# A change to a kernel

A Trainium2 kernel in raw Bass. Each change is traced through the code before it is run; then its result is given, and at the end why.

## The inputs

From the reference program:

~~~python
kernel_name = 'mk_seq_postln_d1_jaxref_r8_14a54f'
~~~

The reference program's inputs, by name, type and shape:

~~~text
L0_attn_hidden_states: float32 [2, 512, 512]
L0_attn_Wq: float32 [512, 4096]
L0_attn_Wk: float32 [512, 1024]
L0_attn_Wv: float32 [512, 1024]
L0_attn_Wo: float32 [4096, 512]
L0_ffn_W_base: float32 [512, 512]
L0_ffn_b_base: float32 [512]
L0_ffn_W_router: float32 [8, 512]
L0_ffn_b_router: float32 [8]
L0_ffn_lora_A: float32 [8, 512, 16]
L0_ffn_lora_B: float32 [8, 16, 512]
~~~

## The kernel

This version passes the check below. Parts that the changes do not touch are left out, as marked.

~~~python
import numpy as np
import concourse.bass as bass
from concourse import mybir
from contextlib import ExitStack
G, B, NI, HG, C = 8, 2, 4, 4, 4
# ... lines 6 to 12 stand in the diff
    if r == 0:
        return p, 4 + i
    if p < 3:
        return {(1, 3): (p + 1, 0), (2, 3): (p + 1, 1), (3, 1): (p + 1, 2), (3, 3): (p + 1, 3)}.get((r, i))
def v_slot(p, tt):
    return (8 * p + tt) % NV
def loads(u, i):
# ... lines 20 to 39 stand in the diff
    for c in range(C):
        yield ("x", 0, c)
    for h in range(HG):
        yield ("wq", 0, h)
    for k in range(2):
        yield ("wv", 0, k)
    yield ("warm",)
    yield ("K", 0)
    yield ("x", 1, 0)
    yield ("x", 1, 1)
    yield ("Q", 0, 0)
# ... lines 51 to 123 stand in the diff
            yield fill[3]
            yield ("PV", t, 3)
            yield ("ln1", i + 1)
            yield ("st1", i + 2)
            yield ("base", i, 0, C)
# ... lines 129 to 172 stand in the diff
    for h in range(HG):
        yield ("W", NT - 1, h)
    yield ("ln1", 6)
    yield ("st1", 7)
    yield ("R", 4)
    yield ("zt", 5)
    yield ("sp", 4)
    yield ("F", 3)
# ... lines 181 to 211 left out
def on_dve(name, key):
# ... lines 213 to 220 left out
    return name == "wo" and key[0] == 0 and key[1] % 2 == 0
class Seen:
    def __init__(self, engine):
        self.engine, self.most = engine, {}
    def wait_ge(self, sem, n):
        if self.most.get(sem.name, 0) < n:
# ... lines 227 to 239 stand in the diff
        wv = [sb("wv_hi", [128, 1024], f32r), sb("wv_lo", [128, 1024], f32r)]
        wo = [sb("wo_hi", [128, NWO, 512], f32r), sb("wo_lo", [128, NWO, 512], f32r)]
        kTs = sb("kT", [128, 2, 512], f32r)
        kT = [kTs[:, 0, :], kTs[:, 1, :]]
# ... lines 244 to 250 stand in the diff
        mask = sb("mask", [128, 512])
# ... lines 252 to 258 stand in the diff
        ones8 = sb("ones8", [128, 8])
        mhalf = sb("mhalf", [128, 1])
        st = sb("st", [128, 8, 6])
        mv = sb("mv", [128, 8, 2])
# ... lines 263 to 283 stand in the diff
            "ht": ["ht", "hwT_hi", "hwT_lo"],
            "consts": ["mask0", "ident0", "mask", "ident", "mhalf", "ones8", "ik"],
        }
        number, sems, unit = {}, {}, {}
        def count(kind, *key, by=1):
            if kind not in sems:
                sems[kind], number[kind], unit[kind] = ctx.enter_context(nc.semaphore(f"s_{kind}")), {}, by
            number[kind][key] = len(number[kind]) + 1
        def done(kind, *key):
            return sems[kind], number[kind][key] * unit[kind]
        pieces = {}
        for name, *key in order:
            if name in PIECES:
                n = pieces[(name, *key)] = len(pieces)
                count(f"raw{n % NRAW}", n, by=16)
                count("hi", name, *key)
                count("lo_dve" if on_dve(name, tuple(key)) else "lo_pool", name, *key)
            elif name in ("S", "S0"):
                for m in range(1 + (name == "S0")):
                    count("S", key[0], key[1] + m)
                    count("max", key[0], key[1] + m)
# ... lines 305 to 314 stand in the diff
                        count(kind, key[0])
                else:
                    count("PVj", *key)
            elif name == "W":
                if key[1] == HG - 1:
                    count("W", key[0])
                    count("y", key[0])
            elif name == "base":
# ... lines 323 to 336 left out
            elif name == "rows":
                count("rows", by=16)
                count("bb", by=16)
                count("br", by=16)
            else:
                for kind in signals.get(name, ()):
                    count(kind, *key)
        def piece_done(name, *key):
# ... lines 345 to 351 stand in the diff
        def give(kind, step, *event):
            free[kind].append((place[step], event))
        pt_slot, turned = {}, []
        for step in order:
            name, *key = step
            if name in ("K", "Q", "Vp"):
                take("A", *step)
                give("A", step, {"K": "kT_lo", "Q": "qT_lo", "Vp": "v_lo"}[name], *key)
            elif name == "S":
                take("S", *step)
                give("S", step, "max", *key)
# ... lines 363 to 374 stand in the diff
                if key[1] == key[0] % NI:
                    give("A", ("PV", key[0]), "oT_lo", key[0])
            elif name == "W":
                if key[1] == 0:
                    take("A", "W", key[0])
                if key[1] == HG - 1:
                    give("A", ("W", key[0]), "y", key[0])
            elif name == "base":
# ... lines 383 to 411 left out
        def halves(name, key):
            if name == "x":
                return [t[:, key[1], key[0] * 512:(key[0] + 1) * 512] for t in xT]
            if name == "wk":
                return [t[:, :] for t in wk]
            if name == "wq":
                return [t[:, key[1], :] for t in wq]
            if name == "wv":
                return [t[:, key[1] * 512:(key[1] + 1) * 512] for t in wv]
            if name == "wo":
                return [t[:, (HG * key[0] + key[1]) % NWO, :] for t in wo]
# ... lines 423 to 433 stand in the diff
        @block.sync
        def _(eng):
            sp_ = Seen(eng)
            for name, *key in order:
                key = tuple(key)
                if name in PIECES:
                    n = pieces[(name, *key)]
                    if n >= NRAW:
                        sp_.wait_ge(*piece_done(*list(pieces)[n - NRAW]))
                    eng.dma_start(raw_of(name, key, True), source(name, key)).then_inc(sems[f"raw{n % NRAW}"], 16)
                elif name == "rows":
# ... lines 445 to 450 stand in the diff
                    eng.dma_start(out_d[k * 128:(k + 1) * 128, :], y[:, k, :]).then_inc(sems["out"], 16)
            eng.wait_ge(sems["out"], 16 * 8)
        @block.gpsimd
        def _(eng):
            pool = Seen(eng)
            for name, *key in order:
                key = tuple(key)
                if name == "consts":
                    eng.memset(mask[:, :], 0.0).then_inc(sems["mask0"], 1)
                    eng.memset(ident[:, :], 0.0).then_inc(sems["ident0"], 1)
                    pool.wait_ge(*done("mask0"))
                    eng.affine_select(out=mask[:, 384:512], in_=mask[:, 384:512], compare_op=ALU.is_ge, fill=-BIG,
                                      base=0, pattern=[[-1, 128]], channel_multiplier=1).then_inc(sems["mask"], 1)
                    pool.wait_ge(*done("ident0"))
                    eng.affine_select(out=ident[:, :], in_=ident[:, :], compare_op=ALU.not_equal, fill=1.0,
                                      base=0, pattern=[[-1, 128]], channel_multiplier=1).then_inc(sems["ident"], 1)
                    eng.memset(mhalf[:, :], -0.5).then_inc(sems["mhalf"], 1)
                    eng.memset(ones8[:, :], 1.0).then_inc(sems["ones8"], 1)
                    for m in range(8):
                        made = eng.memset(ik[:, m:m + 1], 1.0 / (m + 1))
                    made.then_inc(sems["ik"], 1)
                elif name in PIECES and not on_dve(name, key):
                    hi, lo = halves(name, key)
# ... lines 474 to 486 stand in the diff
                    pool.wait_ge(*done("st1_mv", k))
                    eng.tensor_scalar(vs[:, n:n + 1], mv[:, n, 1:2], EPS, None, ALU.add).then_inc(sems["st1_var"], 1)
                    pool.wait_ge(*done("st1_var", k))
                    pool.wait_ge(*done("mhalf"))
                    eng.tensor_tensor(out=rstd[:, n:n + 1], in0=vs[:, n:n + 1], in1=mhalf[:, :],
                                      op=ALU.pow).then_inc(sems["st1"], 1)
                elif name == "zt":
                    k, = key
                    pool.wait_ge(*done("bb"))
                    pool.wait_ge(*done("zt", k))
                    eng.tensor_tensor(out=y[:, k, :], in0=y[:, k, :], in1=bb[:, :], op=ALU.add).then_inc(sems["zb"], 1)
                elif name == "st2" or name == "F" and key[0] < 5:
# ... lines 499 to 505 left out
                    if k < 7:
                        pool.wait_ge(*done("st2", k))
                        eng.tensor_scalar(nmr[:, n:n + 1], mv[:, 4 + n, 0:1], -1.0, rstd[:, 4 + n:5 + n], ALU.mult,
                                          ALU.mult).then_inc(sems["nmr"], 1)
        @block.scalar
        def _(eng):
            act = Seen(eng)
            for name, *key in order:
                key = tuple(key)
                if name in PIECES:
                    n = pieces[(name, *key)]
                    hi, lo = halves(name, key)
                    act.wait_ge(*done(f"raw{n % NRAW}", n))
                    if name == "wk" and key[0]:
# ... lines 520 to 533 stand in the diff
                elif name == "K":
                    u, = key
                    act.wait_ge(*done("K", u))
                    if u:
                        act.wait_ge(*done("S", 4 * u - 1, HG - 1))
                    eng.activation(kT[0], psum("K", u)[:, :], ACT.Copy).then_inc(sems["kT_hi"], 1)
                elif name == "Q":
                    u, h = key
                    act.wait_ge(*done("Q", u, h))
                    if u:
                        act.wait_ge(*done("S", 4 * u - 1, h))
                    eng.activation(qT[0][:, h, :], psum("Q", u, h)[:, :], ACT.Copy).then_inc(sems["qT_hi"], 1)
                elif name == "Vp":
                    p, tt = key
                    act.wait_ge(*done("Vp", p, tt))
                    old = 8 * p + tt - NV
                    if old >= 0:
                        act.wait_ge(*done("PV", 4 * (2 * (2 * (old // 8) + 1) + old % 8 // 4) + 3))
                    eng.activation(v[0][:, v_slot(p, tt), :], psum("Vp", p, tt)[:, 0:256], ACT.Copy).then_inc(sems["v_hi"], 1)
                elif name == "exp":
                    t, h = key
# ... lines 555 to 586 stand in the diff
                    k, = key
                    act.wait_ge(*done("ht", k))
                    if k >= 2:
                        act.wait_ge(*done("F", k - 2))
                    eng.activation(hwT[0][:, k % 2, :], psum("ht", k)[:, 0:128], ACT.Copy).then_inc(sems["hwT_hi"], 1)
                elif name == "fin" and key[0] < 7:
# ... lines 593 to 595 left out
                    eng.activation(y[:, k, :], y[:, k, :], ACT.Identity, bias=nmr[:, n:n + 1],
                                   scale=rstd[:, 4 + n:5 + n]).then_inc(sems["ln2_act"], 1)
        @block.vector
        def _(eng):
            dve = Seen(eng)
            for name, *key in order:
                key = tuple(key)
                if name in PIECES and on_dve(name, key):
                    hi, lo = halves(name, key)
                    dve.wait_ge(*done("hi", name, *key))
                    eng.tensor_tensor(out=lo, in0=raw_of(name, key), in1=hi.bitcast(f32),
                                      op=ALU.subtract).then_inc(sems["lo_dve"], 1)
                elif name == "K":
                    dve.wait_ge(*done("kT_hi", *key))
                    eng.tensor_tensor(out=kT[1], in0=psum("K", *key)[:, :], in1=kT[0].bitcast(f32),
                                      op=ALU.subtract).then_inc(sems["kT_lo"], 1)
                elif name == "Q":
                    u, h = key
                    dve.wait_ge(*done("qT_hi", u, h))
                    eng.tensor_tensor(out=qT[1][:, h, :], in0=psum("Q", u, h)[:, :], in1=qT[0][:, h, :].bitcast(f32),
                                      op=ALU.subtract).then_inc(sems["qT_lo"], 1)
                elif name == "Vp":
                    s = v_slot(*key)
                    dve.wait_ge(*done("v_hi", *key))
                    eng.tensor_tensor(out=v[1][:, s, :], in0=psum("Vp", *key)[:, 0:256], in1=v[0][:, s, :].bitcast(f32),
                                      op=ALU.subtract).then_inc(sems["v_lo"], 1)
                elif name == "S":
                    t, h = key
# ... lines 624 to 673 stand in the diff
                    g, b = divmod(u, B)
                    k = 4 * b + i
                    dve.wait_ge(*(done("y", t - 8) if g else done("rows")))
                    dve.wait_ge(*done("W", t))
                    eng.tensor_tensor(out=y[:, k, :], in0=psum("W", t)[:, :], in1=y[:, k, :], op=ALU.add).then_inc(sems["y"], 1)
                elif name == "st1":
# ... lines 680 to 685 left out
                elif name == "ln1":
                    k, = key
                    n = k % 4
                    dve.wait_ge(*done("st1", k))
                    eng.tensor_scalar(y[:, k, :], y[:, k, :], mv[:, n, 0:1], rstd[:, n:n + 1], ALU.subtract,
                                      ALU.mult).then_inc(sems["ln1"], 1)
# ... lines 692 to 698 stand in the diff
                    q = k % 2
                    lg, so, cu, fk, w8 = (sp[:, q, 8 * m:8 * m + 8] for m in range(5))
                    tau = sp[:, q, 40:41]
                    dve.wait_ge(*done("ra_half", k))
                    eng.tensor_tensor(out=rl[:, q, :], in0=psum("R", k)[:, 0:136], in1=rl[:, q, :],
# ... lines 704 to 706 left out
                    eng.tensor_tensor(out=lg, in0=rl[:, q, 0:8], in1=br[:, :], op=ALU.add).then_inc(sems["sp0"], 1)
# ... lines 708 to 711 left out
                    eng.tensor_tensor_scan(cu, ones8[:, :], so, -1.0, ALU.mult, ALU.add).then_inc(sems["sp2"], 1)
# ... lines 713 to 717 left out
                    eng.tensor_scalar(w8, lg, tau, 0.0, ALU.subtract, ALU.max).then_inc(sems["sp4"], 1)
                    dve.wait_ge(*done("sp4", k))
                    eng.tensor_tensor(
# ... lines 721 to 723 left out
                        op=ALU.mult).then_inc(sems["hw"], 1)
                elif name == "ht":
                    q = key[0] % 2
                    dve.wait_ge(*done("hwT_hi", *key))
                    eng.tensor_tensor(out=hwT[1][:, q, :], in0=psum("ht", *key)[:, 0:128], in1=hwT[0][:, q, :].bitcast(f32),
                                      op=ALU.subtract).then_inc(sems["hwT_lo"], 1)
                elif name == "fin" and key[0] == 7:
                    dve.wait_ge(*done("st2", 7))
                    eng.tensor_scalar(y[:, 7, :], y[:, 7, :], mv[:, 7, 0:1], rstd[:, 7:8], ALU.subtract,
                                      ALU.mult).then_inc(sems["ln2_dve"], 1)
                if name == "F":
                    k, = key
                    dve.wait_ge(*done("zb", k))
                    dve.wait_ge(*done("F", k))
                    eng.tensor_tensor(out=y[:, k, :], in0=psum("base", k)[:, :], in1=y[:, k, :],
                                      op=ALU.add).then_inc(sems["y2"], 1)
# ... lines 740 to 745 left out
                    eng.bn_aggr(mv[:, n, :], st[:, n, :]).then_inc(sems["st2_mv"], 1)
        @block.tensor
        def _(eng):
            pe = Seen(eng)
            half3 = ((0, 0), (0, 1), (1, 0))
# ... lines 751 to 757 stand in the diff
                    pe.wait_ge(*done("ident"))
                    for n in range(6):
                        eng.matmul(bank[4][:, 0:128], ident[:, :], ident[:, :], start=True, stop=True)
                elif name == "K":
                    u, = key
                    g, b = divmod(u, B)
                    out = psum("K", u)[:, :]
                    xs = [[t[:, c, b * 512:(b + 1) * 512] for t in xT] for c in range(C)]
                    pe.wait_ge(*piece_done("wk", g))
                    for c in range(C):
                        pe.wait_ge(*done("hi", "x", b, c))
                        for w in range(2):
                            eng.matmul(out, wk[w][:, c * 128:(c + 1) * 128], xs[c][0], start=c == 0 and w == 0, stop=False)
                    for c in range(C):
                        pe.wait_ge(*piece_done("x", b, c))
                        made = eng.matmul(out, wk[0][:, c * 128:(c + 1) * 128], xs[c][1], start=False, stop=c == C - 1)
                    made.then_inc(sems["K"], 1)
                elif name == "Q":
# ... lines 776 to 778 left out
                    pe.wait_ge(*piece_done("wq", g, h))
                    for c in range(C):
                        pe.wait_ge(*piece_done("x", b, c))
                        for w, x in half3:
                            made = eng.matmul(out, wq[w][:, h, c * 128:(c + 1) * 128], xT[x][:, c, b * 512:(b + 1) * 512],
                                              start=c == 0 and w + x == 0, stop=c == C - 1 and w == 1)
                    made.then_inc(sems["Q"], 1)
                elif name == "Vp":
                    p, tt = key
                    out = psum("Vp", p, tt)[:, 0:256]
                    for k in range(2):
                        pe.wait_ge(*piece_done("wv", p, k))
                    for c in range(C):
                        pe.wait_ge(*piece_done("x", tt // 4, c))
                        for x, w in half3:
                            made = eng.matmul(out, xT[x][:, c, tt * 128:(tt + 1) * 128], wv[w][:, c * 256:(c + 1) * 256],
                                              start=c == 0 and w + x == 0, stop=c == C - 1 and x == 1)
                    made.then_inc(sems["Vp"], 1)
                elif name == "S":
# ... lines 798 to 803 left out
                    for q, k in half3:
                        made = eng.matmul(out, qT[q][:, h, i * 128:(i + 1) * 128], kT[k][:, 0:w], start=q + k == 0, stop=q == 1)
                    made.then_inc(sems["S"], 1)
                elif name == "S0":
                    t, h = key
                    u = t // NI
                    o = psum("S0", t, h)[:, :].rearrange("p (h s n) -> p h s n", h=2, s=2)
                    pe.wait_ge(*done("kT_lo", u))
                    for m in range(2):
                        pe.wait_ge(*done("qT_lo", u, h + m))
# ... lines 814 to 827 stand in the diff
                    g, b = divmod(u, B)
# ... lines 829 to 834 stand in the diff
                                          stop=j == i and a == 1)
                    made.then_inc(sems["PV" if j == i else "PVj"], 1)
                elif name == "W":
                    t, h = key
                    g = t // NI // B
                    s = (HG * g + h) % NWO
                    pe.wait_ge(*piece_done("wo", g, h))
                    pe.wait_ge(*done("oT_lo", t))
                    for a, w in half3:
                        made = eng.matmul(psum("W", t)[:, :], oT[a][:, t % 2, h * 128:(h + 1) * 128], wo[w][:, s, :],
                                          start=h == 0 and a + w == 0, stop=h == HG - 1 and a == 1)
                    if h == HG - 1:
                        made.then_inc(sems["W"], 1)
                elif name == "zt":
                    k, = key
                    out = psum("zt", k)
                    pe.wait_ge(*done("ln1", k))
                    for c in range(C):
                        made = eng.transpose(out[:, c * 128:(c + 1) * 128], y[:, k, c * 128:(c + 1) * 128], ident[:, :])
                    made.then_inc(sems["zt"], 1)
                elif name == "base":
                    k, c0, c1 = key
                    pe.wait_ge(*done("zT_lo", k))
# ... lines 858 to 864 stand in the diff
                elif name == "R":
                    k, = key
                    out = psum("R", k)[:, 0:272].rearrange("p (a n) -> p a n", a=2)
                    pe.wait_ge(*piece_done("wra"))
# ... lines 869 to 875 stand in the diff
                    k, = key
                    pe.wait_ge(*done("hw", k))
                    eng.transpose(psum("ht", k)[:, 0:128], hw[:, k % 2, :], ident[:, :]).then_inc(sems["ht"], 1)
                elif name == "F":
                    k, = key
                    pe.wait_ge(*piece_done("lb"))
                    pe.wait_ge(*done("hwT_lo", k))
                    for h, w in half3:
                        made = eng.matmul(psum("base", k)[:, :], hwT[h][:, k % 2, :], lb[w], start=False, stop=h == 1)
                    made.then_inc(sems["F"], 1)
def kernel(L0_attn_hidden_states, L0_attn_Wq, L0_attn_Wk, L0_attn_Wv, L0_attn_Wo, L0_ffn_W_base, L0_ffn_b_base,
# ... lines 887 to 901 left out
    args = [nc.dram_tensor(f"in_{n}", a.shape, mybir.dt.from_np(a.dtype), kind="ExternalInput").ap()
            for n, a in arrays.items()]
    args.append(nc.dram_tensor("out", (1024, 512), mybir.dt.float32, kind="ExternalOutput").ap())
# ... lines 905 to 907 left out
~~~

## The check

Each version is built for the chip and then run in the instruction-level simulator with its race detector on. The run must end, and the outputs must be finite and agree with the reference within bounds. A version can fail by a data race, a semaphore race, a deadlock, NaN or inf, wrong values, a read of memory that it has not written, or a refusal by the build. The simulator fills memory that was never written with NaN and refuses most reads of bytes that still belong to an earlier tile. The race detector takes semaphore waits and drains, with what follows from them, as order. Queue order serves between TensorE's matmuls and transposes, except in the row-tile case below; on another engine it does not order a compute instruction's write after an earlier compute instruction's read, whatever the distance. It also counts as data races, when nothing orders them, two engines on one PSUM bank and 32-partition quadrant, reads included; two matmuls from different row tiles of one tiling mode into one bank and quadrant; and two Pool instructions in which different Q7 cores both read or both write the same 16 partitions, the cores being counted from each operand's start partition. A wait on an engine's compute instruction covers its earlier compute instructions. Most reads of SBUF or PSUM bytes last written under another tensor's name are refused, padding included.

## Change 1, to the kernel above

~~~diff
--- before.py
+++ after.py
@@ -6,7 +6,8 @@
 NU, NT = G * B, G * B * NI
 SCALE = 128.0 ** -0.5
 EPS = 1e-5
-NRAW, NWO, NV, NPT = 6, 6, 12, 4
+NRAW, NWO, NV, NPT = 4, 4, 12, 4
+TWO15 = 32768.0
 BIG = 3.0e38
 def v_tile(u, i):
     p, r = divmod(u, 4)
@@ -20,20 +21,49 @@
     g, b = divmod(u, B)
     out = []
     if b == 0 and i == 0 and g:
-        out += [("wo", g, 2), ("wo", g, 3)]
+        out += [("wo", g, h) for h in range(HG)]
     if g == G - 1:
         if b == 0:
-            out += {0: [("wra",)], 3: [("lb",)]}.get(i, [("wb", 2 * i - 2), ("wb", 2 * i - 1)])
+            out += {0: [("wra",)], 1: [("wb", 0), ("wb", 1)], 3: [("lb",), ("wb", 2), ("wb", 3)]}.get(i, [])
         return out
-    if b == 0:
-        if i in (1, 2):
-            out += [("wo", g + 1, i - 1)]
-    else:
-        out += {0: [("wk", g + 1), ("wq", g + 1, 0)], 1: [("wq", g + 1, 1), ("wq", g + 1, 2)],
-                2: [("wq", g + 1, 3)]}.get(i, [])
+    if b == 0 and i == 3:
+        out += [("wk", g + 1), ("wq", g + 1, 0)]
+    if b == 1:
+        out += {0: [("wq", g + 1, 1), ("wq", g + 1, 2)], 1: [("wq", g + 1, 3)]}.get(i, [])
         if u % 4 == 1 and i < 2 and u // 4 < 3:
             out += [("wv", u // 4 + 1, i)]
     return out
+def ahead(t, others):
+    if t >= NT:
+        yield from others
+        return
+    others = list(others)
+    if t % NI == 0:
+        yield ("S0", t, 0)
+        yield ("exp", t, 0)
+        yield ("exp", t, 1)
+        yield from others[0:1]
+        yield ("S0", t, 2)
+        yield ("norm", t, 0)
+        yield ("exp", t, 2)
+        yield ("exp", t, 3)
+        yield from others[1:2]
+        yield ("rest", t, 0)
+        others = others[2:]
+    else:
+        for h in range(HG):
+            yield ("S", t, h)
+            if h == 2:
+                yield ("norm", t, 0)
+            if h == 3:
+                yield ("rest", t, 0)
+            yield ("exp", t, h)
+            yield from others[0:1]
+            others = others[1:]
+    yield ("norm", t, 1)
+    yield from others[0:2]
+    yield ("rest", t, 1)
+    yield from others[2:]
 def plan():
     yield ("consts",)
     yield ("wk", 0)
@@ -51,73 +81,71 @@
     yield ("x", 1, 2)
     yield ("x", 1, 3)
     yield ("Q", 0, 1)
-    yield ("wo", 0, 0)
     yield ("Q", 0, 2)
-    yield ("wo", 0, 1)
     yield ("S0", 0, 0)
     yield ("exp", 0, 0)
     yield ("exp", 0, 1)
     yield ("Q", 0, 3)
-    yield ("wo", 0, 2)
-    yield ("wo", 0, 3)
+    yield ("norm", 0, 0)
     yield ("Vp", 0, 0)
+    yield ("rest", 0, 0)
     yield ("S0", 0, 2)
     yield ("exp", 0, 2)
     yield ("exp", 0, 3)
-    yield ("norm", 0)
+    yield ("wo", 0, 0)
+    yield ("wo", 0, 1)
     yield ("Vp", 0, 1)
-    yield ("Vp", 0, 2)
+    yield ("norm", 0, 1)
+    yield ("rest", 0, 1)
+    yield from ahead(1, [("Vp", 0, 2), ("wo", 0, 2), ("Vp", 0, 3), ("wo", 0, 3)])
     yield ("rows",)
+    yield ("cast", 0, 0)
     for t in range(NT):
         u, i = divmod(t, NI)
         late = u == NU - 1
         tv = v_tile(u, i)
-        fill = [("W", t - 1, h) for h in range(HG)] if t else [("Vp", 0, 3)]
-        if i == NI - 1 and u + 1 < NU:
+        fill = [("W", t - 1, h) for h in range(HG)] if t else []
+        for j in range(2, i + 1):
+            yield ("cast", t, j)
+        if i == 2 and u + 1 < NU:
             yield ("K", u + 1)
-            yield ("T", t, 0)
-            yield ("T", t, 1)
-            if u == NU - 2:
+            yield ("PV", t, 0)
+            yield ("Q", u + 1, 0)
+            yield ("PV", t, 1)
+            yield ("Q", u + 1, 1)
+            yield ("PV", t, 2)
+            yield ("Q", u + 1, 2)
+            yield fill.pop(0)
+            yield ("Q", u + 1, 3)
+            yield fill.pop(0)
+            yield from ahead(t + 2, fill)
+        elif not late:
+            yield from ahead(t + 2, [("PV", t, j) for j in range(i + 1)] + fill)
+            if u == NU - 2 and i == 3:
                 yield ("st1", 0)
                 yield ("st1", 1)
-            yield ("Q", u + 1, 0)
-            yield ("PV", t, 0)
-            yield ("T", t, 2)
-            yield ("PV", t, 1)
-            yield ("Q", u + 1, 1)
-            yield ("T", t, 3)
-            yield ("PV", t, 2)
-            yield ("Q", u + 1, 2)
-            yield ("PV", t, 3)
-            if u == NU - 2:
                 yield ("ln1", 0)
-            yield ("Q", u + 1, 3)
-            if tv:
-                yield fill.pop(0)
-            yield ("S0", t + 1, 0)
-            yield ("exp", t + 1, 0)
-            yield ("exp", t + 1, 1)
-            yield fill.pop(0)
-            yield ("S0", t + 1, 2)
-            yield ("exp", t + 1, 2)
-            yield ("exp", t + 1, 3)
-            yield ("norm", t + 1)
-            if tv:
-                yield ("Vp", *tv)
-            if u == NU - 2:
-                yield fill.pop(0)
                 yield ("zt", 0)
-            yield from fill
-        elif t == NT - 1:
-            yield ("T", t, 0)
+        elif i < 3:
+            pv = [("PV", t, j) for j in range(i + 1)]
+            if i:
+                fill.insert(2, ("F", i - 1))
+            yield from ahead(t + 2, pv[0:1] + fill[0:2] + pv[1:] + fill[2:])
+            yield ("R", i)
+            yield ("ln1", i + 1)
+            yield ("sp", i)
+            yield ("st1", i + 2)
+            yield ("base", i, 0, C)
+            yield ("zt", i + 1)
+            if i:
+                yield ("fin", i - 1)
+            yield ("ht", i)
+        else:
             yield from fill[0:2]
-            yield ("T", t, 1)
             yield ("F", i - 1)
-            yield ("T", t, 2)
             yield ("PV", t, 0)
             yield ("R", i)
             yield ("sp", i)
-            yield ("T", t, 3)
             yield ("PV", t, 1)
             yield fill[2]
             yield ("PV", t, 2)
@@ -129,44 +157,11 @@
             yield ("zt", i + 1)
             yield ("fin", i - 1)
             yield ("ht", i)
-        else:
-            yield ("S", t + 1, 0)
-            yield ("T", t, 0)
-            if late and i:
-                yield fill.pop(0)
-            if i >= 1:
-                yield ("T", t, 1)
-            yield ("exp", t + 1, 0)
-            yield ("S", t + 1, 1)
-            yield fill.pop(0)
-            if late and i:
-                yield ("F", i - 1)
-            if i >= 2:
-                yield ("T", t, 2)
-            yield ("exp", t + 1, 1)
-            yield ("S", t + 1, 2)
-            yield ("exp", t + 1, 2)
-            yield ("S", t + 1, 3)
-            yield ("exp", t + 1, 3)
-            yield ("norm", t + 1)
-            for j in range(i + 1):
-                if j and fill:
-                    yield fill.pop(0)
-                yield ("PV", t, j)
-                if late and j == min(1, i):
-                    yield ("R", i)
-                    yield ("ln1", i + 1)
-                    yield ("sp", i)
-            if tv:
-                yield ("Vp", *tv)
-            yield from fill
-            if late:
-                yield ("st1", i + 2)
-                yield ("base", i, 0, C)
-                yield ("zt", i + 1)
-                if i:
-                    yield ("fin", i - 1)
-                yield ("ht", i)
+        if t + 1 < NT:
+            for j in range(min(2, (t + 1) % NI + 1)):
+                yield ("cast", t + 1, j)
+        if tv:
+            yield ("Vp", *tv)
         yield from loads(u, i)
     yield ("ln1", 5)
     yield ("st1", 6)
@@ -227,13 +222,13 @@
             self.engine.wait_ge(sem, n)
             self.most[sem.name] = n
 def post_ln_block(nc, xT_d, x_d, wq_d, wk_d, wv_d, wo_d, wb_d, wra_d, lb_d, bb_d, br_d, out_d):
-    f32, f32r = mybir.dt.float32, mybir.dt.float32r
+    f32, f32r, f16 = mybir.dt.float32, mybir.dt.float32r, mybir.dt.float16
     ALU, ACT = mybir.AluOpType, mybir.ActivationFunctionType
     ctx = ExitStack()
     with ctx:
         def sb(name, shape, dt=f32):
             return ctx.enter_context(nc.sbuf_tensor(name, shape, dt))
-        raw = sb("raw", [128, NRAW, 544])
+        raw = sb("raw", [128, NRAW * 512 + 32])
         xT = [sb("xT_hi", [128, C, 1024], f32r), sb("xT_lo", [128, C, 1024], f32r)]
         wq = [sb("wq_hi", [128, HG, 512], f32r), sb("wq_lo", [128, HG, 512], f32r)]
         wk = [sb("wk_hi", [128, 512], f32r), sb("wk_lo", [128, 512], f32r)]
@@ -244,7 +239,9 @@
         qT = [sb("qT_hi", [128, HG, 512], f32r), sb("qT_lo", [128, HG, 512], f32r)]
         vs_ = sb("v", [128, 2, NV, 256], f32r)
         v = [vs_[:, 0, :, :], vs_[:, 1, :, :]]
-        pr = sb("pr", [128, 8, 512])
+        pr = sb("pr", [128, HG, 512])
+        p16 = sb("p16", [128, 2, 2048], f16)
+        pT16 = sb("pT16", [128, 4, 2048], f16)
         pT = [sb("pT_hi", [128, NPT, 512], f32r), sb("pT_lo", [128, NPT, 512], f32r)]
         oT = [sb("oT_hi", [128, 2, 512], f32r), sb("oT_lo", [128, 2, 512], f32r)]
         y = sb("y", [128, 8, 512])
@@ -252,7 +249,7 @@
         ident = sb("ident", [128, 128])
         mx = sb("mx", [128, 8])
         rs = sb("rs", [128, 8])
-        ri = sb("ri", [128, 8])
+        ri = sb("ri", [128, 2, 8])
         bb = sb("bb", [128, 512])
         br = sb("br", [128, 8])
         ik = sb("ik", [128, 8])
@@ -263,21 +260,21 @@
         vs = sb("vs", [128, 8])
         rstd = sb("rstd", [128, 8])
         nmr = sb("nmr", [128, 4])
-        sp = sb("sp", [128, 2, 64])
-        hw = sb("hw", [128, 2, 128])
-        rl = sb("rl", [128, 2, 136])
         hwT = [sb("hwT_hi", [128, 2, 128], f32r), sb("hwT_lo", [128, 2, 128], f32r)]
         bank = [ctx.enter_context(nc.psum_tensor(f"bank{n}", [128, 512], f32)) for n in range(8)]
         zT = wq
         wb = [[x[:, c * 512:(c + 1) * 512] for x in wv] for c in range(2)]
-        wb += [[x[:, s, :] for x in wo] for s in (2, 3)]
+        wb += [[x[:, s, :] for x in wq] for s in (2, 3)]
+        sp = raw[:, 0:128].rearrange("p (q n) -> p q n", q=2)
+        hw = raw[:, 512:768].rearrange("p (q n) -> p q n", q=2)
+        rl = raw[:, 768:1040].rearrange("p (q n) -> p q n", q=2)
         wras = vs_[:, :, 8:11, :].rearrange("p s a n -> p s (a n)")[:, :, 0:544]
         wra = [wras[:, 0, :], wras[:, 1, :]]
         lb = [x[:, :] for x in wk]
         order = list(plan())
         signals = {
             "K": ["K", "kT_hi", "kT_lo"], "Q": ["Q", "qT_hi", "qT_lo"], "Vp": ["Vp", "v_hi", "v_lo"],
-            "T": ["T", "pT_hi", "pT_lo"], "exp": ["exp"], "rows": ["rows", "biases"],
+            "cast": ["pT_hi", "pT_lo"], "exp": ["exp"], "rows": ["rows", "biases"],
             "st1": ["st1_bn", "st1_mv", "st1_var", "st1"], "ln1": ["ln1"], "zt": ["zt", "zT_hi", "zT_lo", "zb"],
             "R": ["R"], "base": ["base"],
             "sp": ["ra_half", "ra", "sp0", "sp1", "sp2", "sp3", "sp4", "hw"],
@@ -305,10 +302,13 @@
                 if name == "S0":
                     count("masked", *key)
             elif name == "norm":
+                count("ri0", *key)
                 count("ri", *key)
-                count("p0", *key)
-                for h in range(1, HG):
-                    count("p", key[0], h)
+                for h in range(2):
+                    count("p_hi", key[0], 2 * key[1] + h)
+            elif name == "rest":
+                count("p_lo", *key)
+                count(f"turned{key[1]}", key[0], by=16)
             elif name == "PV":
                 if key[1] == key[0] % NI:
                     for kind in ("PV", "oT_hi", "oT_lo"):
@@ -345,7 +345,7 @@
             return done("lo_dve" if on_dve(name, key) else "lo_pool", name, *key)
         def pv_done(t, j):
             return done("PV", t) if j == t % NI else done("PVj", t, j)
-        free = {"S": [(n, None) for n in (0, 1, 2)], "T": [(n, None) for n in (3, 4)], "A": [(n, None) for n in (5, 6, 7)]}
+        free = {"S": [(n, None) for n in (0, 1, 2)], "A": [(n, None) for n in (3, 4, 5, 6, 7)]}
         place, freed = {}, {}
         def take(kind, *step):
             place[step], freed[step] = free[kind].pop(0)
@@ -363,12 +363,12 @@
             elif name == "S0":
                 take("S", *step)
                 give("S", step, "max", key[0], key[1] + 1)
-            elif name in ("T", "zt"):
-                take("T", *step)
-                give("T", step, "pT_lo" if name == "T" else "zT_lo", *key)
-                if name == "T":
-                    pt_slot[tuple(key)] = len(turned)
-                    turned.append(tuple(key))
+            elif name == "zt":
+                take("S", *step)
+                give("S", step, "zT_lo", *key)
+            elif name == "cast":
+                pt_slot[tuple(key)] = len(turned)
+                turned.append(tuple(key))
             elif name == "PV":
                 if key[1] == 0:
                     take("A", "PV", key[0])
@@ -423,11 +423,19 @@
             return wra if name == "wra" else wb[key[0]] if name == "wb" else lb
         def raw_of(name, key, blocks=False):
             cols = 544 if name == "wra" else 512
-            r = raw[:, pieces[(name, *key)] % NRAW, 0:cols]
+            at = 512 * (3 if name == "wra" else pieces[(name, *key)] % NRAW)
+            r = raw[:, at:at + cols]
             parts = {"wk": C, "wq": C, "wv": 2, "wra": C}.get(name)
             return r.rearrange("p (c n) -> p c n", c=parts) if parts and blocks else r
-        def probs(t, h):
-            return pr[:, 4 * (t % 2) + h, :]
+        def halves_of_probs(t, h):
+            w = 128 * (t % NI + 1)
+            both = p16[:, h // 2, 0:4 * w].rearrange("p (s h n) -> p s h n", s=2, h=2)
+            return both[:, 0, h % 2, :], both[:, 1, h % 2, :]
+        def turned_of(t, j, s):
+            w = 128 * (t % NI + 1)
+            two = 2 * (t % 2)
+            x = pT16[:, two:two + 2, 0:4 * w].rearrange("p a (s h n) -> p a s h n", s=2, h=2)
+            return x[:, :, s, :, j * 128:(j + 1) * 128]
         def psum(*step):
             return bank[place[step]]
         block = ctx.enter_context(nc.Block())
@@ -445,6 +453,16 @@
                     eng.dma_start(bb[:, :], bb_d.rearrange("(a n) -> a n", a=1).to_broadcast([128, 512])).then_inc(sems["bb"], 16)
                     eng.dma_start(br[:, :], br_d.rearrange("(a n) -> a n", a=1).to_broadcast([128, 8])).then_inc(sems["br"], 16)
                     eng.dma_start(y[:, :, :], x_d.rearrange("(k p) n -> p k n", p=128)).then_inc(sems["rows"], 16)
+                elif name == "rest":
+                    t, q = key
+                    cols = 512 * (t % NI + 1)
+                    sp_.wait_ge(*done("p_lo", t, q))
+                    if t >= 2:
+                        sp_.wait_ge(*done("pT_hi", t - 2, (t - 2) % NI))
+                        sp_.wait_ge(*done("pT_lo", t - 2, (t - 2) % NI))
+                    eng.dma_start_transpose(
+                        pT16[:, 2 * (t % 2) + q, 0:cols].rearrange("p (c n) -> p c n", n=128),
+                        p16[:, q, 0:cols]).then_inc(sems[f"turned{q}"], 16)
                 elif name == "fin":
                     k, = key
                     sp_.wait_ge(*done("ln2_dve" if k == 7 else "ln2_act", k))
@@ -474,13 +492,15 @@
                     pool.wait_ge(*done("hi", name, *key))
                     eng.tensor_tensor(out=lo, in0=raw_of(name, key), in1=hi.bitcast(f32),
                                       op=ALU.subtract).then_inc(sems["lo_pool"], 1)
-                elif name == "norm":
-                    t, = key
-                    w = 128 * (t % NI + 1)
-                    k = 4 * (t % 2)
-                    pool.wait_ge(*done("ri", t))
-                    eng.tensor_tensor(out=pr[:, k, 0:w], in0=pr[:, k, 0:w], in1=ri[:, k:k + 1].to_broadcast([128, w]),
-                                      op=ALU.mult).then_inc(sems["p0"], 1)
+                elif name == "cast":
+                    t, j = key
+                    s = pt_slot[t, j]
+                    for q in range(2):
+                        pool.wait_ge(*done(f"turned{q}", t))
+                    if s >= NPT:
+                        pool.wait_ge(*pv_done(*turned[s - NPT]))
+                    eng.tensor_copy(pT[1][:, s % NPT, :].rearrange("p (a h n) -> p a h n", a=2, h=2),
+                                    turned_of(t, j, 1)).then_inc(sems["pT_lo"], 1)
                 elif name == "st1":
                     k, = key
                     n = k % 4
@@ -520,14 +540,14 @@
                         act.wait_ge(*done("K", 2 * key[0] - 1))
                     elif name == "wq" and key[0]:
                         act.wait_ge(*done("Q", 2 * key[0] - 1, key[1]))
-                    elif name == "wo" and HG * key[0] + key[1] >= NWO:
-                        act.wait_ge(*done("W", 8 * ((HG * key[0] + key[1] - NWO) // HG) + 7))
+                    elif name == "wo" and key[0]:
+                        act.wait_ge(*done("W", 8 * key[0] - 1))
                     elif name == "wv" and key[0]:
                         act.wait_ge(*done("Vp", key[0] - 1, 7))
                     elif name == "wra":
                         act.wait_ge(*done("PV", 47))
                     elif name == "wb":
-                        act.wait_ge(*(done("Vp", 3, 7) if key[0] < 2 else done("W", 55)))
+                        act.wait_ge(*(done("Vp", 3, 7) if key[0] < 2 else done("Q", NU - 1, key[0])))
                     elif name == "lb":
                         act.wait_ge(*done("K", NU - 1))
                     eng.activation(hi, raw_of(name, key), ACT.Copy).then_inc(sems["hi"], 1)
@@ -555,32 +575,46 @@
                     w = 128 * (t % NI + 1)
                     k = 4 * (t % 2) + h
                     act.wait_ge(*done("max", t, h))
-                    eng.activation(pr[:, k, 0:w], pr[:, k, 0:w], ACT.Exp, bias=mx[:, k:k + 1], scale=-1.0,
+                    eng.activation(pr[:, h, 0:w], pr[:, h, 0:w], ACT.Exp, bias=mx[:, k:k + 1], scale=-1.0,
                                    accum_out=rs[:, k:k + 1]).then_inc(sems["exp"], 1)
-                elif name == "T":
+                elif name == "norm":
+                    t, q = key
+                    w = 128 * (t % NI + 1)
+                    act.wait_ge(*done("ri", t, q))
+                    if t:
+                        act.wait_ge(*done(f"turned{q}", t - 1))
+                    for h in (2 * q, 2 * q + 1):
+                        k = 4 * (t % 2) + h
+                        eng.activation(halves_of_probs(t, h)[0], pr[:, h, 0:w], ACT.Copy,
+                                       scale=ri[:, 1, k:k + 1]).then_inc(sems["p_hi"], 1)
+                elif name == "cast":
                     t, j = key
                     s = pt_slot[t, j]
-                    act.wait_ge(*done("T", t, j))
+                    for q in range(2):
+                        act.wait_ge(*done(f"turned{q}", t))
                     if s >= NPT:
                         act.wait_ge(*pv_done(*turned[s - NPT]))
-                    eng.activation(pT[0][:, s % NPT, :], psum("T", t, j)[:, :], ACT.Copy).then_inc(sems["pT_hi"], 1)
+                    eng.activation(pT[0][:, s % NPT, :].rearrange("p (a h n) -> p a h n", a=2, h=2),
+                                   turned_of(t, j, 0), ACT.Copy).then_inc(sems["pT_hi"], 1)
                 elif name == "PV" and key[1] == key[0] % NI:
                     t = key[0]
                     act.wait_ge(*done("PV", t))
                     if t >= 2:
                         act.wait_ge(*done("W", t - 2))
-                    eng.activation(oT[0][:, t % 2, :], psum("PV", t)[:, :], ACT.Copy).then_inc(sems["oT_hi"], 1)
+                    eng.activation(oT[0][:, t % 2, :], psum("PV", t)[:, :], ACT.Copy, scale=1 / TWO15).then_inc(sems["oT_hi"], 1)
                 elif name == "zt":
                     k, = key
                     act.wait_ge(*done("zt", k))
-                    if k >= 4:
-                        act.wait_ge(*done("base", k - 4))
-                        act.wait_ge(*done("R", k - 4))
+                    if k >= 2:
+                        act.wait_ge(*done("base", k - 2))
+                        act.wait_ge(*done("R", k - 2))
                     else:
-                        act.wait_ge(*done("Q", NU - 1, HG - 1))
-                    eng.activation(zT[0][:, k % 4, :], psum("zt", k)[:, :], ACT.Copy).then_inc(sems["zT_hi"], 1)
+                        act.wait_ge(*done("Q", NU - 1, 1))
+                    eng.activation(zT[0][:, k % 2, :], psum("zt", k)[:, :], ACT.Copy).then_inc(sems["zT_hi"], 1)
                 elif name == "sp":
                     k, = key
+                    for piece in list(pieces)[-NRAW:]:
+                        act.wait_ge(*piece_done(*piece))
                     act.wait_ge(*done("R", k))
                     eng.activation(rl[:, k % 2, :], psum("R", k)[:, 136:272], ACT.Copy).then_inc(sems["ra_half"], 1)
                 elif name == "ht":
@@ -624,50 +658,53 @@
                     w = 128 * (t % NI + 1)
                     k = 4 * (t % 2) + h
                     dve.wait_ge(*done("mask"))
-                    if t >= 2:
-                        dve.wait_ge(*done("T", t - 2, (t - 2) % NI))
+                    if t:
+                        dve.wait_ge(*done("p_lo", t - 1, h // 2))
                     dve.wait_ge(*done("S", t, h))
                     eng.tensor_tensor_reduce(
-                        out=pr[:, k, 0:w], in0=psum("S", t, h)[:, 0:w], in1=mask[:, 512 - w:512], scale=-SCALE, scalar=BIG,
+                        out=pr[:, h, 0:w], in0=psum("S", t, h)[:, 0:w], in1=mask[:, 512 - w:512], scale=-SCALE, scalar=BIG,
                         op0=ALU.add, op1=ALU.min, accum_out=mx[:, k:k + 1]).then_inc(sems["max"], 1)
                 elif name == "S0":
                     t, h = key
                     k = 4 * (t % 2) + h
                     o = psum("S0", t, h)[:, :].rearrange("p (h s n) -> p h s n", h=2, s=2)
                     dve.wait_ge(*done("mask"))
-                    if t >= 2:
-                        dve.wait_ge(*done("T", t - 2, (t - 2) % NI))
+                    if t:
+                        dve.wait_ge(*done("p_lo", t - 1, h // 2))
                     dve.wait_ge(*done("S", t, h + 1))
                     eng.tensor_tensor(
-                        out=pr[:, k:k + 2, 0:128], in0=o[:, :, 1, :],
+                        out=pr[:, h:h + 2, 0:128], in0=o[:, :, 1, :],
                         in1=mask[:, 384:512].rearrange("p (a n) -> p a n", a=1).to_broadcast([128, 2, 128]),
                         op=ALU.add).then_inc(sems["masked"], 1)
                     dve.wait_ge(*done("masked", t, h))
                     for m in range(2):
                         eng.tensor_tensor_reduce(
-                            out=pr[:, k + m, 0:128], in0=o[:, m, 0, :], in1=pr[:, k + m, 0:128], scale=-SCALE, scalar=BIG,
+                            out=pr[:, h + m, 0:128], in0=o[:, m, 0, :], in1=pr[:, h + m, 0:128], scale=-SCALE, scalar=BIG,
                             op0=ALU.add, op1=ALU.min, accum_out=mx[:, k + m:k + m + 1]).then_inc(sems["max"], 1)
                 elif name == "norm":
-                    t, = key
+                    t, q = key
+                    k = 4 * (t % 2) + 2 * q
+                    dve.wait_ge(*done("exp", t, 2 * q + 1))
+                    eng.reciprocal(ri[:, 0, k:k + 2], rs[:, k:k + 2]).then_inc(sems["ri0"], 1)
+                    dve.wait_ge(*done("ri0", t, q))
+                    eng.tensor_scalar(ri[:, 1, k:k + 2], ri[:, 0, k:k + 2], TWO15, None, ALU.mult).then_inc(sems["ri"], 1)
+                elif name == "rest":
+                    t, q = key
                     w = 128 * (t % NI + 1)
-                    k = 4 * (t % 2)
-                    dve.wait_ge(*done("exp", t, HG - 1))
-                    eng.reciprocal(ri[:, k:k + 4], rs[:, k:k + 4]).then_inc(sems["ri"], 1)
-                    dve.wait_ge(*done("ri", t))
-                    for h in range(1, HG):
-                        p = pr[:, k + h, 0:w]
-                        eng.tensor_scalar(p, p, ri[:, k + h:k + h + 1], None, ALU.mult).then_inc(sems["p"], 1)
-                elif name == "T":
-                    t, j = key
-                    s = pt_slot[t, j] % NPT
-                    dve.wait_ge(*done("pT_hi", t, j))
-                    eng.tensor_tensor(out=pT[1][:, s, :], in0=psum("T", t, j)[:, :], in1=pT[0][:, s, :].bitcast(f32),
-                                      op=ALU.subtract).then_inc(sems["pT_lo"], 1)
+                    dve.wait_ge(*done("ri", t, q))
+                    for h in (2 * q, 2 * q + 1):
+                        k = 4 * (t % 2) + h
+                        hi, lo = halves_of_probs(t, h)
+                        dve.wait_ge(*done("p_hi", t, h))
+                        made = eng.scalar_tensor_tensor(out=lo, in0=pr[:, h, 0:w], scalar=ri[:, 1, k:k + 1], in1=hi,
+                                                        op0=ALU.mult, op1=ALU.subtract)
+                    made.then_inc(sems["p_lo"], 1)
                 elif name == "PV" and key[1] == key[0] % NI:
                     t = key[0]
                     dve.wait_ge(*done("oT_hi", t))
-                    eng.tensor_tensor(out=oT[1][:, t % 2, :], in0=psum("PV", t)[:, :], in1=oT[0][:, t % 2, :].bitcast(f32),
-                                      op=ALU.subtract).then_inc(sems["oT_lo"], 1)
+                    eng.scalar_tensor_tensor(
+                        out=oT[1][:, t % 2, :], in0=psum("PV", t)[:, :], scalar=1 / TWO15, in1=oT[0][:, t % 2, :].bitcast(f32),
+                        op0=ALU.mult, op1=ALU.subtract).then_inc(sems["oT_lo"], 1)
                 elif name == "W" and key[1] == HG - 1:
                     t = key[0]
                     u, i = divmod(t, NI)
@@ -692,7 +729,7 @@
                 elif name == "zt":
                     k, = key
                     dve.wait_ge(*done("zT_hi", k))
-                    eng.tensor_tensor(out=zT[1][:, k % 4, :], in0=psum("zt", k)[:, :], in1=zT[0][:, k % 4, :].bitcast(f32),
+                    eng.tensor_tensor(out=zT[1][:, k % 2, :], in0=psum("zt", k)[:, :], in1=zT[0][:, k % 2, :].bitcast(f32),
                                       op=ALU.subtract).then_inc(sems["zT_lo"], 1)
                 elif name == "sp":
                     k, = key
@@ -751,7 +788,7 @@
             for name, *key in order:
                 key = tuple(key)
                 step = (name, key[0]) if name in ("PV", "W", "base") else (name, *key)
-                if name in ("K", "Q", "Vp", "S", "S0", "T", "zt", "R", "ht") or name in ("PV", "W", "base") and key[1] == 0:
+                if name in ("K", "Q", "Vp", "S", "S0", "zt", "R", "ht") or name in ("PV", "W", "base") and key[1] == 0:
                     if freed[step]:
                         pe.wait_ge(*done(*freed[step]))
                 if name == "warm":
@@ -814,14 +851,6 @@
                         for q in range(2):
                             made = eng.matmul(o[:, m, :, :], qT[q][:, h + m, 0:128], kTs[:, :, 0:128], start=q == 0, stop=q == 1)
                         made.then_inc(sems["S"], 1)
-                elif name == "T":
-                    t, j = key
-                    out = psum("T", t, j)
-                    pe.wait_ge(*done("ident"))
-                    for h in range(HG):
-                        pe.wait_ge(*(done("p", t, h) if h else done("p0", t)))
-                        made = eng.transpose(out[:, h * 128:(h + 1) * 128], probs(t, h)[:, j * 128:(j + 1) * 128], ident[:, :])
-                    made.then_inc(sems["T"], 1)
                 elif name == "PV":
                     t, j = key
                     u, i = divmod(t, NI)
@@ -829,6 +858,7 @@
                     s, k = v_slot(g // 2, 4 * b + j), pt_slot[t, j] % NPT
                     cols = slice((g % 2) * 128, (g % 2) * 128 + 128)
                     pe.wait_ge(*done("v_lo", g // 2, 4 * b + j))
+                    pe.wait_ge(*done("pT_hi", t, j))
                     pe.wait_ge(*done("pT_lo", t, j))
                     for a, p in half3:
                         made = eng.matmul(psum("PV", t)[:, :], v[a][:, s, cols], pT[p][:, k, :], start=j == 0 and a + p == 0,
@@ -858,7 +888,7 @@
                     for c in range(c0, c1):
                         pe.wait_ge(*piece_done("wb", c))
                         for z, w in half3:
-                            made = eng.matmul(psum("base", k)[:, :], zT[z][:, k % 4, c * 128:(c + 1) * 128], wb[c][w],
+                            made = eng.matmul(psum("base", k)[:, :], zT[z][:, k % 2, c * 128:(c + 1) * 128], wb[c][w],
                                               start=c == 0 and z + w == 0, stop=False)
                     if c1 == C:
                         made.then_inc(sems["base"], 1)
@@ -869,7 +899,7 @@
                     pe.wait_ge(*done("zT_lo", k))
                     for c in range(C):
                         for z in range(2):
-                            made = eng.matmul(out, zT[z][:, k % 4, c * 128:(c + 1) * 128], wras[:, :, c * 136:(c + 1) * 136],
+                            made = eng.matmul(out, zT[z][:, k % 2, c * 128:(c + 1) * 128], wras[:, :, c * 136:(c + 1) * 136],
                                               start=c == 0 and z == 0, stop=c == C - 1 and z == 1)
                     made.then_inc(sems["R"], 1)
                 elif name == "ht":
~~~

### Trace

1. Hunks in order.
- Constants: `NRAW, NWO` go 6 to 4; `TWO15` is new.
- `loads`: all four `wo` of a group at b=0, i=0. `wk` and `wq 0` move to b=0, i=3. `wb`/`lb` are regrouped. `ahead` is added.
- `plan`: the work runs two tiles ahead, with steps `norm(t,q)`, `rest(t,q)`, `cast(t,j)` in place of `T`.
- Buffers: `raw` becomes flat [128, 2080]. `pr` has 4 slots. `p16`, `pT16` (fp16) are new, and `ri` has two rows. `sp`, `hw`, `rl` become views of `raw`; `wb` 2,3 move to `wq` slots 2,3.
- Semaphores: `ri0`, `p_hi`, `p_lo`, `turned0/1` (by 16). PSUM pools: S = 0..2, A = 3..7.
- `raw_of` puts `wra` at column 1536 always.
- Sync: a transposing DMA per `rest`. Pool: `cast` low half. ACT: `norm`, `cast`, scaled `oT`, new waits. DVE: `norm`, `rest`, scaled `oT`. PE: `T` removed, `PV` waits for `pT_hi` too. `zT` uses k % 2.

2. Space, in bytes per partition: raw 8320, xT 32768, wq 16384, wk 4096, wv 8192, wo 16384, kT 4096, qT 16384, v 24576, pr 8192, p16 8192, pT16 16384, pT 16384, oT 8192, y 16384, mask 2048, ident 512, bb 2048, hwT 2048. These give 211584. The small tensors add about 600, near 212200. The Trainium skill's SBUF page leaves about 208 KiB = 212992 usable, so the sum fits narrowly.

3. Does the `turned{q}` semaphore mix two DMAs in flight? `rest(t,q)` waits for `p_lo(t,q)`. DVE reaches that after `p_hi(t,h)`, which ACT writes after `act.wait_ge(*done(f"turned{q}", t - 1))`. Thus one DMA per semaphore is in flight. Both transposes issue from SP, a single stream.

4. Overwrites of `p16`, `pT16` and `pr`. High halves wait for `turned{q}` of t-1, and low halves follow `p_hi`. The `pT16` pair t % 2 waits for both casts of t-2. `pr[:, h]` at t waits for `p_lo(t-1, h//2)`; the final `made` covers both heads, and its `p_hi` waits cover ACT's reads. Ordered.

5. `T` took with it the waits on `p`, `p0` and `ident`. `cast` waits for both `turned` counts on ACT and on Pool. A `pT` slot is reused after `pv_done(*turned[s - NPT])`. For t=0, slot 0 is PV(0,0); for t=3, slots 6..9 wait for turned[2..5], which are PV steps of t=1,2, plus none of t=3. `PV` waits for both halves.

6. Cyclic waits? At loop t=2 the order has casts of 2, K(1), PV and Q(1), then `ahead(4)`. `rest(4,q)` on SP waits for casts of t=2, already ahead in the order. K(1) copying waits for S(3,3), emitted by `ahead(3)` in loop 1. `wo(g)` waits for W(8g-1), whose last matmul is in loop 8g before `loads`. `wk(g+1)` waits for K(2g+1), emitted at u=2g, i=2. No cycle appears.

7. Operands: ACT and Pool copy fp16 SBUF to f32r SBUF in four-dimensional patterns. The DMA transpose is 2-byte, issued from SP, into SBUF, with 128 partitions. DVE's `scalar_tensor_tensor` has at most one PSUM input. These meet the rules.

8. Staging slots. `at = 512 * (3 if name == "wra" else pieces[(name, *key)] % NRAW)`. Does the index of `wra` give slot 3? Pieces in `plan` before the loop: wk 1, x0 4, wq 4, wv 2, x1 4 = 15, then wo(0,0..3) = 19. `ahead(1, ...)` yields all four of its others.

9. Loop pieces before `wra`: for g = 0..6, `wk` and `wq 0` at i=3 and three more `wq` at b=1 make 5 each, 35. `wo` for g = 1..7 makes 28. `wv` at u = 1, 5, 9 makes 6. The sum 19 + 35 + 28 + 6 = 88. Thus wo(7,0..3) are n = 84..87, and `wra` is n = 88, since the `wo` list precedes `wra` in the same `loads(14, 0)`. 88 % 4 = 0, not 3.

10. What does SP wait for? For n = 87 (wo(7,3), columns 1536:2048) it waits for piece 83. For n = 88 it runs `sp_.wait_ge(*piece_done(*list(pieces)[n - NRAW]))`, piece 84, wo(7,0), which lived at columns 0:512. It then writes columns 1536:2080. Nothing stands between the two in the order, as `loads` yields them one after another.

11. Does completion of piece 84 imply anything on 87? Its low half on Pool waits for `hi` of 84, and ACT's `hi` of 87 comes after that, waiting for raw3. So neither the landing of DMA 87, nor ACT's read of columns 1536:2048, nor Pool's read is covered. The DMA page of the Trainium skill says two DMAs, even through one queue, are not ordered; a completion semaphore is needed. The two writes overlap in 512 columns with no wait between them.

12. The mirror case: `lb` is n = 91, slot 3, columns 1536:2048. SP waits for piece 87 only, not 88, so `lb` may overwrite `wra` before it is split. That is a second unordered pair. Columns 0:512, `wb` 2 with n = 92, wait for 88, harmless.

13. The aliases `sp`, `hw`, `rl`: ACT waits for the last four pieces, n = 90..93, and Pool's order covers 88 and 89 as well. The later DVE writes follow `ra_half`. `zT` slots 0,1 wait for Q(15,1), and `wb` 2,3 wait for Q(15,2) and Q(15,3). These hold.

14. Lines 181 to 211 are left out, so the piece kinds are taken from the printed uses. The count of 88 rests on printed yields. The finding holds on every schedule, since the detector goes by waits: two DMA writes into `raw[:, 1536:2048]` are unordered when `wra` is fetched. No earlier stop was found. The forecast is a data race.

Verdict before the run: it fails with a data race (chance of passing: 7 in 100).

### Result

The version failed with a data race.

~~~text
RaceCondition: Single-core race (core 0)
WRITE(raw) without proper synchronization with prior op WRITE(raw) that updates s_raw3 to 352, but this WRITE only waited on s_raw3 >= 336. Both are SDMA packets (numbered per (queue, engine) ring, over the whole run, in the order their producers registered them): prior is packets on HWDGE queue of SP (qSPDynamicHW) engines 0,1,2,3,4,5,6,7,8,9,10,11,12,13,14,15 (#208 on engine 0); current is packets on HWDGE queue of SP (qSPDynamicHW) engines 0,1,2,3,4,5,6,7,8,9,10,11,12,13,14,15 (#209 on engine 0): same ring (engine 0), but no packet from #208 up to (not including) #209 carries DMB or WB, and [cut]
Prior Instruction I-576 :  SP DMACopy wait:S[s_lo_pool]>=72 out=[dt.float32@raw_set+1536:[[2080, 128], [1, 512]]] in=[dt.float32@in_wo_set+2031616:[[512, 128], [1, 512]]] queue=qSPDynamicHW mode=Copy oob_is_err=True cce_op=AluOpType.bypass single_packet=False ant_dge_precooked=True  update:S[s_raw3]+=16
Current Instruction I-578 :  SP DMACopy wait:S[s_lo_pool]>=73 out=[dt.float32@raw_set+1536:[[2080, 128], [136, 4], [1, 136]]] in=[dt.float32@in_wra_set:[[136, 128], [17408, 4], [1, 136]]] queue=qSPDynamicHW mode=Copy oob_is_err=True cce_op=AluOpType.bypass single_packet=False ant_dge_precooked=True  update:S[s_raw0]+=16
~~~

## Trying a fix

Steps 9 to 12 found it: I-576 (`wo`, n = 87, `s_raw3` to 352) and I-578 (`wra`, n = 88, `s_raw0`) both write from `raw` column 1536; `s_raw3 >= 336` covers only n = 83. Fetching `wra` as n = 87 aligns slot and wait, also for `lb`.

~~~diff
--- before.py
+++ after.py
@@ -25,5 +25,5 @@
     if g == G - 1:
         if b == 0:
-            out += {0: [("wra",)], 1: [("wb", 0), ("wb", 1)], 3: [("lb",), ("wb", 2), ("wb", 3)]}.get(i, [])
+            out[3:3] = {0: [("wra",)], 1: [("wb", 0), ("wb", 1)], 3: [("lb",), ("wb", 2), ("wb", 3)]}.get(i, [])
         return out
     if b == 0 and i == 3:
~~~

`wra` becomes n = 87, whose wait on piece 83 frees columns 1536:2048, and `lb`, n = 91, waits for `wra`. `wo` (7, 3) becomes n = 88 in columns 0:512 after piece 84. Later numbers stay, and no space is added. `W` (56, 3) comes in the next loop, so no cycle is expected. The remaining risk is a hidden fault in the tail, where the `raw` aliases and two `zT` slots are first used. Chance of passing: 82 in 100.

The patched version passed the check.

The run confirms that the reordered loads pass the whole check, tail included; the patched version was not run on a chip. The patch cures the fault: every wait still goes by number, and now names the last user of the columns. It gives up only that wo(7,3) is fetched one place later. A further wait on SP before `wra` would also do. "Steps 9 to 12 found it" should stop at 11: the pair of step 12 was already ordered.

## Why change 1 failed

The rule that decides the case is in the Trainium skill's DMA page: a shared queue does not order one DMA's write after another's, and the completion semaphore does. Before the change `raw` was `[128, NRAW, 544]`, and place and wait both followed the piece's number, so no piece shared bytes with another slot. A chip could be harmed: `wra` bytes may land over wo(7,3) before ACT and Pool have split it.

The trace in hindsight. The forecast was right. Steps 8 to 11 decided it, and the message confirms both writes and the missing wait.
Step 12 is false: "`lb` may overwrite `wra` before it is split". Between them SP runs rest(60), which waits for `p_lo` of 60 and for `pT_hi` and `pT_lo` of (58,2). On ACT, Pool and DVE those come after the split of `wra`, so the pair is ordered. In the patched version `lb`, n = 91, also waits directly for `wra`, n = 87.
The left-out lines of `on_dve` do not alter this.

To carry over. When a staging ring gives one piece a fixed place, compute that piece's number modulo the new ring size and compare it with the place. Where they differ, the reuse wait names another piece, and some other order must put the last uses of the bytes actually written before the new write, as `rest(60)` does for `lb`.
